# A change to a kernel

A Trainium2 kernel in Tile. Each change is traced through the code before it is run; then its result is given, and at the end why.

## The inputs

From the reference program:

~~~python
kernel_name = 'mk_seq_preln_d1_jaxref_r8_dd3721'
_drawn_inputs = setup_inputs
def setup_inputs(seed: int=0):
    np.random.seed(seed)
    _w = jnp.asarray
    def _L0_attn_setup():
        import jax, jax.numpy as jnp
        import numpy as np
        B, L, D_IN, D_OUT, H, WIN = (1, 256, 128, 128, 16, 64)
        D_H = D_OUT // H
        key = jax.random.key(seed)
        ks = jax.random.split(key, 5)
        s = 0.02
        return {'x': jax.random.normal(ks[0], (B, L, D_IN), dtype=jnp.float32), 'Wq': jax.random.normal(ks[1], (D_IN, D_OUT), dtype=jnp.float32) * s, 'Wk': jax.random.normal(ks[2], (D_IN, D_OUT), dtype=jnp.float32) * s, 'Wv': jax.random.normal(ks[3], (D_IN, D_OUT), dtype=jnp.float32) * s, 'Wo': jax.random.normal(ks[4], (D_OUT, D_IN), dtype=jnp.float32) * s}
    _L0_attn_in = _L0_attn_setup()
    def _L0_ffn_setup():
        import jax, jax.numpy as jnp
        import numpy as np
        TOP_K = 2
        CAPACITY_FACTOR = 1.0
        key = jax.random.key(seed)
        ks = jax.random.split(key, 4)
        sl, bs, hs, ffn, E = (256, 8, 128, 512, 8)
        x = jax.random.normal(ks[0], (sl, bs, hs), dtype=jnp.float32)
        w_router = jax.random.normal(ks[1], (hs, E), dtype=jnp.float32) * 0.02
        w1 = jax.random.normal(ks[2], (E, hs, ffn), dtype=jnp.float32) * 0.02
        w2 = jax.random.normal(ks[3], (E, ffn, hs), dtype=jnp.float32) * 0.02
        bias = jnp.zeros((1, 1, hs), dtype=jnp.float32)
        return {'x': x, 'w_router': w_router, 'w1': w1, 'w2': w2, 'bias': bias}
    _L0_ffn_in = _L0_ffn_setup()
    _d = {'L0_attn_x': _L0_attn_in['x'], 'L0_attn_Wq': _L0_attn_in['Wq'], 'L0_attn_Wk': _L0_attn_in['Wk'], 'L0_attn_Wv': _L0_attn_in['Wv'], 'L0_attn_Wo': _L0_attn_in['Wo'], 'L0_ffn_w_router': _L0_ffn_in['w_router'], 'L0_ffn_w1': _L0_ffn_in['w1'], 'L0_ffn_w2': _L0_ffn_in['w2'], 'L0_ffn_bias': _L0_ffn_in['bias']}
    _x0 = _d['L0_attn_x']
    _d['L0_attn_x'] = jax.random.normal(jax.random.fold_in(jax.random.key(seed), 1), (8, 1024, 128), dtype=_x0.dtype)
    del _x0
    return _d
def setup_inputs(seed=0):
    import zlib
    import numpy as np
    out = dict(_drawn_inputs(seed))
    spreads = {'L0_ffn_bias': (0.0, 0.1)}
    factors = {'L0_attn_Wq': 8.0,
     'L0_attn_Wk': 8.0,
     'L0_attn_Wv': 8.0,
     'L0_attn_Wo': 7.971,
     'L0_ffn_w_router': 5.303,
     'L0_ffn_w1': 4.756,
     'L0_ffn_w2': 4.689}
    for name, (base, spread) in spreads.items():
        noise = np.random.default_rng([zlib.crc32(name.encode()), seed]).standard_normal(out[name].shape)
        drawn = base * np.exp(spread * noise) if base else spread * noise
        out[name] = jnp.asarray(drawn.astype(out[name].dtype))
    for name, factor in factors.items():
        out[name] = (out[name] * factor).astype(out[name].dtype)
    return out
~~~

## The kernel

This version passes the check below. Parts that the changes do not touch are left out, as marked.

~~~python
from contextlib import ExitStack
import concourse.bass as bass
import concourse.tile as tile
from concourse import mybir
from concourse.masks import make_identity
from concourse._compat import with_exitstack
F32 = mybir.dt.float32
BF16 = mybir.dt.bfloat16
I32 = mybir.dt.int32
AF = mybir.ActivationFunctionType
ALU = mybir.AluOpType
AX = mybir.AxisListType
PSUM = bass.MemoryType.PSUM
DRAM = bass.MemoryType.DRAM
P = 128
D = 128
H = 16
DH = D // H
WIN = 64
E = 8
TOP_K = 2
FFN = 512
W = D + 4
EPS = 1e-5
NEG = -1.0e30
NQ = 4
PE_, DVE_, ACT_, POOL_ = (
    mybir.EngineType.PE, mybir.EngineType.DVE, mybir.EngineType.Activation,
    mybir.EngineType.Pool,
)
def bc(ap, n):
    return ap.unsqueeze(2).to_broadcast([ap.shape[0], ap.shape[1], n])
def bc_mid(ap, n):
    return ap.unsqueeze(1).to_broadcast([ap.shape[0], n, ap.shape[1]])
def run(steps, n=None):
    while n is None or n > 0:
        if next(steps, steps) is steps:
            break
        n = None if n is None else n - 1
# ... lines 40 to 53 left out
):
    nc = tc.nc
    B, L, _ = x.shape
    NJ = L // P
    NT = B * NJ
    T = B * L
    CAP = TOP_K * T // E
    NSLOT = E * CAP
    NS = CAP // P
    NW = 2 * NJ
    LP = L + WIN
    HALF = L // 2
    KB = WIN + 32
    SCALE = DH ** -0.5
    const = ctx.enter_context(tc.tile_pool(name="const", bufs=1))
    big = ctx.enter_context(tc.tile_pool(name="big", bufs=1))
    wpool = ctx.enter_context(tc.tile_pool(name="wpool", bufs=2))
    dram = ctx.enter_context(tc.tile_pool(name="dram", bufs=1, space=DRAM))
    xb = dram.tile([NSLOT, W], F32, tag="xb", name="xb")
    acc = dram.tile([T + CAP, D], F32, tag="acc", name="acc")
    def apart(put, group):
        tc.declare_no_dep(put.ins, group=group, reason="no two of them write one row")
        tc.add_to_no_dep_group(group, put.ins)
    def load_w(e):
        w1_sb = wpool.tile([P, FFN], F32, tag="w1", name=f"w1_{e}")
        w2_sb = wpool.tile([P, FFN // P, D], F32, tag="w2", name=f"w2_{e}")
        nc.sync.dma_start(out=w1_sb, in_=w1[e])
        nc.sync.dma_start(out=w2_sb, in_=w2[e].rearrange("(c p) d -> p c d", p=P))
        return w1_sb, w2_sb
    ident = const.tile([P, P], F32, tag="ident", name="ident")
    with ExitStack() as ph:
        c1 = ph.enter_context(tc.tile_pool(name="c1", bufs=1))
        xr = ph.enter_context(tc.tile_pool(name="xr", bufs=5))
        a1 = ph.enter_context(tc.tile_pool(name="a1", bufs=1))
        a2 = ph.enter_context(tc.tile_pool(name="a2", bufs=2))
        a3 = ph.enter_context(tc.tile_pool(name="a3", bufs=3))
        ps_u = ph.enter_context(tc.tile_pool(name="ps_u", bufs=3, space=PSUM))
        ps_t = ph.enter_context(tc.tile_pool(name="ps_t", bufs=2, space=PSUM))
        ph.enter_context(tc.manual_schedule(engines={PE_, DVE_, ACT_, POOL_}))
        xrow = {}
        def load_x(b):
            if b < B:
                xrow[b] = xr.tile([P, NJ, D], F32, tag="x", name=f"x_{b}")
                x_b = x[b].rearrange("(j p) d -> p j d", p=P)
                for half in (slice(0, 4), slice(4, 8)) if b == 0 else (slice(0, 8),):
                    nc.sync.dma_start(out=xrow[b][:, half], in_=x_b[:, half])
        load_x(0)
        wq_in = c1.tile([P, D], F32, tag="wqi", name="wq_in")
        wk_in = c1.tile([P, D], F32, tag="wki", name="wk_in")
        wv_sb = c1.tile([P, D], F32, tag="wv", name="wv_sb")
        wo_sb = c1.tile([P, D], F32, tag="wo", name="wo_sb")
        wr_sb = c1.tile([P, E], F32, tag="wr", name="wr_sb")
        bias_sb = c1.tile([P, D], F32, tag="bias", name="bias_sb")
# ... lines 107 to 114 left out
        m32 = c1.tile([32, 4 * P + 2 * KB], F32, tag="m32", name="m32")
# ... lines 116 to 119 left out
        nc.gpsimd.memset(m32, 0.0)
        def select(t, cmp, base, pattern, mult):
            nc.gpsimd.affine_select(
                out=t, in_=t, compare_op=cmp, fill=NEG, base=base,
                pattern=pattern, channel_multiplier=mult,
            )
# ... lines 126 to 132 left out
        i32s = c1.tile([P, 32], F32, tag="i32s", name="i32s")
# ... lines 134 to 136 left out
        i32 = c1.tile([P, 8, 32], BF16, tag="i32", name="i32")
        nc.vector.tensor_copy(i32, bc_mid(i32s, 8))
        i32f = c1.tile([32, 4, 32], F32, tag="i32f", name="i32f")
        nc.vector.tensor_copy(i32f, bc_mid(i32s[0:32], 4))
        selr = c1.tile([P, 4], F32, tag="selr", name="selr")
        nc.vector.tensor_tensor(selr, i32s[:, 0:4], i32s[:, 4:8], ALU.add)
        nc.vector.tensor_tensor(selr, selr, i32s[:, 8:12], ALU.add)
        sel = c1.tile([P, 4, P], BF16, tag="sel", name="sel")
        nc.vector.tensor_scalar(sel, bc(selr, P), -1.0, None, ALU.mult)
        ident_b = c1.tile([P, P], BF16, tag="identb", name="ident_b")
        nc.vector.tensor_copy(ident_b, ident)
        padq = c1.tile([P, 4, 32], BF16, tag="padq", name="padq")
        nc.vector.tensor_copy(padq, bc(i32s[:, 0:4], 32))
        ms = c1.tile([P, 4, KB], BF16, tag="ms", name="ms")
        mt = c1.tile([P, 2, 2, P], BF16, tag="mt", name="mt")
        padk = c1.tile([P, 4, KB], BF16, tag="padk", name="padk")
        def masks():
            pmk = ps_u.tile([P, 2, 512], F32, tag="u", name="pmk")
# ... lines 155 to 165 left out
        wq_sb = c1.tile([P, D], F32, tag="wq", name="wq_sb")
        wk_sb = c1.tile([P, D], F32, tag="wk", name="wk_sb")
        for t_sb, t_in in ((wq_sb, wq_in), (wk_sb, wk_in)):
            nc.scalar.copy(
                t_sb.rearrange("p (g d r) -> p g d r", g=NQ, r=4),
                t_in.rearrange("p (g r d) -> p g d r", g=NQ, r=4),
            )
        lt = c1.tile([P, P], F32, tag="lt", name="lt")
        ones = c1.tile([P, P], F32, tag="ones", name="ones")
        rev = c1.tile([P, E], F32, tag="rev", name="rev")
        first_slot = c1.tile([P, E], F32, tag="fs", name="first_slot")
        tok = c1.tile([P, NT], F32, tag="tok", name="tok")
        zeros = c1.tile([P, NS, W], F32, tag="zeros", name="zeros")
        cnt = [
            c1.tile([P, NJ + 1, E], F32, tag=f"cnt{i}", name=f"cnt{i}") for i in range(2)
        ]
        last_cnt = None
        def late_constants():
            nc.gpsimd.memset(lt, 1.0)
            nc.gpsimd.affine_select(
                out=lt, in_=lt, compare_op=ALU.is_gt, fill=0.0, base=0,
                pattern=[[1, P]], channel_multiplier=-1,
            )
            nc.gpsimd.memset(ones, 1.0)
            for e in range(E):
                nc.gpsimd.memset(rev[:, e : e + 1], float(E - e))
                nc.gpsimd.memset(first_slot[:, e : e + 1], float(e * CAP))
            tok_i = c1.tile([P, NT], I32, tag="toki", name="tok_i")
            nc.gpsimd.iota(tok_i, pattern=[[P, NT]], base=0, channel_multiplier=1)
            nc.gpsimd.tensor_copy(tok, tok_i)
            nc.gpsimd.memset(zeros, 0.0)
            slot_i = c1.tile([P, NS], I32, tag="sloti", name="slot_i")
            nc.gpsimd.iota(slot_i, pattern=[[1, NS]], base=T, channel_multiplier=NS)
            nc.gpsimd.tensor_copy(zeros[:, :, W - 1], slot_i)
            nc.gpsimd.memset(cnt[1][:, NJ, :], 0.0)
        def clear_xb(e):
            nc.scalar.dma_start(
                out=xb[e * CAP : (e + 1) * CAP, :].rearrange("(p n) d -> p n d", p=P), in_=zeros
            )
        kt_b, kbd_b, qbd_b, xnt_b, mx_b = [], [], [], [], []
        for i in range(2):
            xnt_b.append(a1.tile([P, LP], F32, tag=f"xnt{i}", name=f"xnt{i}"))
            kt_b.append(a1.tile([P, LP], F32, tag=f"kt{i}", name=f"kt{i}"))
            kbd_b.append(a1.tile([P, 4, HALF + WIN], F32, tag=f"kbd{i}", name=f"kbd{i}"))
            qbd_b.append(a1.tile([P, 4, HALF], F32, tag=f"qbd{i}", name=f"qbd{i}"))
            mx_b.append(a1.tile([P, 4, 32], BF16, tag=f"mx{i}", name=f"mx{i}"))
            nc.gpsimd.memset(xnt_b[i][:, 0:WIN], 0.0)
            nc.gpsimd.memset(kt_b[i][:, 0:WIN], 0.0)
        vbd_b = [
            a1.tile([P, 4, NQ, 4, 32], F32, tag=f"vbd{k}", name=f"vbd{k}") for k in range(4)
        ]
        obd = a1.tile([P, 4, 32], F32, tag="obd", name="obd")
        nc.gpsimd.memset(obd, 0.0)
        for r in range(4):
            nc.gpsimd.memset(obd[:, r, DH * r : DH * (r + 1)], 1.0)
        def constant_parts(i):
            nc.gpsimd.memset(kbd_b[i], 0.0)
            nc.gpsimd.memset(qbd_b[i], 0.0)
            nc.gpsimd.memset(mx_b[i], 0.0)
            nc.gpsimd.memset(vbd_b[2 * i], 0.0)
            nc.gpsimd.memset(vbd_b[2 * i + 1], 0.0)
        def inv_sqrt(v, name, on):
            y = a2.tile(list(v.shape), F32, tag=f"ln_y{v.shape[1]}", name=f"y_{name}")
            t = a2.tile(list(v.shape), F32, tag=f"ln_t{v.shape[1]}", name=f"t_{name}")
            yi = y.bitcast(I32)
            nc.vector.tensor_scalar(yi, v.bitcast(I32), 1, None, ALU.logical_shift_right)
            nc.vector.tensor_scalar(yi, yi, -1, 0x5F3759DF, ALU.mult, ALU.add)
            on.tensor_scalar(v, v, -0.5, None, ALU.mult)
            for i in range(3):
                on.tensor_tensor(t, y, y, ALU.mult)
                on.tensor_tensor(t, t, v, ALU.mult)
                if on is nc.vector:
                    on.scalar_tensor_tensor(
                        v if i == 2 else y, t, 1.5, y, op0=ALU.add, op1=ALU.mult
                    )
                else:
                    on.tensor_scalar(t, t, 1.5, None, ALU.add)
                    on.tensor_tensor(v if i == 2 else y, t, y, ALU.mult)
        def layernorm(src, dst, name, own="", rows_on=nc.gpsimd):
            n = src.shape[1]
            s = a2.tile([P, n], F32, tag="ln_s" + own, name=f"s_{name}")
            nc.vector.tensor_reduce(out=s, in_=src, axis=AX.X, op=ALU.add)
            nc.vector.tensor_scalar(s, s, 1.0 / D, None, ALU.mult)
            rows_on.tensor_tensor(dst, src, bc(s, D), ALU.subtract)
            yield
            sq = a1.tile([P, D], F32, tag="ln_sq", name=f"sq_{name}")
            r = a2.tile([P, n], F32, tag="ln_r" + own, name=f"r_{name}")
            for j in range(n):
                nc.scalar.activation(sq, dst[:, j], AF.Square, accum_out=r[:, j : j + 1])
            yield
            nc.vector.tensor_scalar(r, r, 1.0 / D, EPS, ALU.mult, ALU.add)
            inv_sqrt(r, name, rows_on)
            rows_on.tensor_tensor(dst, dst, bc(r, D), ALU.mult)
        def transpose_tiles(src, dst, name):
            n = src.shape[1]
            pt = ps_t.tile([P, 4, P], F32, tag="pt", name=f"tp_{name}")
            for k in range(n):
                nc.tensor.transpose(pt[:, k, :], src[:, k, :], ident)
            nc.vector.tensor_copy(dst, pt[:, 0:n].rearrange("p k t -> p (k t)"))
        xns, qts, units, ctxs = {}, {}, {}, {}
        def normalise(b):
            xn = xns[b] = a2.tile([P, NJ, D], F32, tag="xn", name=f"xn_{b}")
            yield from layernorm(xrow[b], xn, f"a{b}")
            yield
        def normalise_half(b, i):
            if i == 0:
                xns[b] = a2.tile([P, NJ, D], F32, tag="xn", name=f"xn_{b}")
            half = slice(4 * i, 4 * i + 4)
            yield from layernorm(
                xrow[b][:, half], xns[b][:, half], f"a{b}_{i}", f"_{4 * i}", nc.vector
            )
            yield
        def turn(b, i):
            transpose_tiles(
                xns[b][:, 4 * i : 4 * i + 4],
                xnt_b[b % 2][:, WIN + i * HALF : WIN + (i + 1) * HALF], f"x{b}_{i}",
            )
        def queries_keys(b, i):
            if i == 0:
                qts[b] = a2.tile([P, L], F32, tag="qt", name=f"qt_{b}")
            xnt, qt, kt = xnt_b[b % 2], qts[b], kt_b[b % 2]
            cols = slice(i * HALF, (i + 1) * HALF)
            pcols = slice(WIN + i * HALF, WIN + (i + 1) * HALF)
            pq = ps_t.tile([P, 512], F32, tag="pt", name=f"pq_{b}_{i}")
            nc.tensor.matmul(pq, lhsT=wq_sb, rhs=xnt[:, pcols], start=True, stop=True)
            nc.vector.tensor_scalar(qt[:, cols], pq, SCALE, None, ALU.mult)
            pk = ps_t.tile([P, 512], F32, tag="pt", name=f"pk_{b}_{i}")
            nc.tensor.matmul(pk, lhsT=wk_sb, rhs=xnt[:, pcols], start=True, stop=True)
            nc.vector.tensor_copy(kt[:, pcols], pk)
        def diagonal(vbd):
            return bass.AP(
                tensor=vbd.tensor, offset=vbd.offset,
                ap=[list(vbd.ap[0]), list(vbd.ap[1]), [32 + DH, 4], [1, DH]],
            )
        def values(b, i):
            xnt = xnt_b[b % 2]
            pv = ps_t.tile([P, 4, D], F32, tag="pt", name=f"pv_{b}_{i}")
            for k in range(4):
                w0 = (4 * i + k) * 64
                nc.tensor.matmul(
                    pv[:, k, :], lhsT=xnt[:, w0 : w0 + P], rhs=wv_sb, start=True, stop=True
                )
            vbd = vbd_b[i].rearrange("p k g r c -> p (k g) (r c)")
            nc.scalar.copy(
                diagonal(vbd), pv.rearrange("p k (g r d) -> p (k g) r d", g=NQ, r=4)
            )
        def steps_of(*calls):
            for call, *args in calls:
                call(*args)
                yield
        def prepare(b):
            return steps_of(
                (turn, b, 0), (turn, b, 1), (queries_keys, b, 0), (queries_keys, b, 1),
                *((values, b, i) for i in range(4)),
            )
        def spread(b, i):
            qt, kt, qbd, kbd = qts[b], kt_b[b % 2], qbd_b[i], kbd_b[i]
            for r in range(4):
                nc.sync.dma_start(
                    out=qbd[r::4, r, :], in_=qt[r::4, i * HALF : (i + 1) * HALF]
                )
                nc.sync.dma_start(
                    out=kbd[r::4, r, :], in_=kt[r::4, i * HALF : (i + 1) * HALF + WIN]
                )
        def quad(g):
            return slice(32 * g, 32 * (g + 1))
        def scores(b, j):
            c0 = (j % 4) * P
            qt, kbd, mxs = qts[b], kbd_b[j // 4], mx_b[j % 2]
            mx = a2.tile([P, NQ, 4], F32, tag="mx", name=f"mx_{b}_{j}")
            for u in range(2):
                units[u] = ps_u.tile([P, 2, 512], F32, tag="u", name=f"s_{b}_{j}_{u}")
            def place(g, qs):
                return units[g // 2][qs, g % 2, 0 : 4 * KB].rearrange("p (r k) -> p r k", r=4)
            for g in range(NQ):
                nc.tensor.matmul(
                    place(g, slice(0, P)),
                    lhsT=i32[quad(g), 0:4, :].rearrange("p n q -> p (n q)"), rhs=ms[quad(g)],
                    start=True, stop=False, skip_group_check=True, tile_position=(32 * g, 0),
                )
            if j == 0:
                for g in range(NQ):
                    nc.tensor.matmul(
                        place(g, slice(0, P)),
                        lhsT=padq[quad(g)].rearrange("p n q -> p (n q)"), rhs=padk[quad(g)],
                        start=False, stop=False, skip_group_check=True,
                        tile_position=(32 * g, 0),
                    )
            for blk in range(4):
                for g in range(NQ):
                    q0 = j * P + 32 * blk
                    nc.tensor.matmul(
                        place(g, slice(32 * blk, 32 * (blk + 1))),
                        lhsT=qt[quad(g), q0 : q0 + 32],
                        rhs=kbd[quad(g), :, c0 + 32 * blk : c0 + 32 * blk + KB],
                        start=False, stop=True, skip_group_check=True,
                        tile_position=(32 * g, 32 * blk),
                    )
            for u in range(2):
                nc.vector.tensor_reduce(
                    out=mx[:, 2 * u : 2 * u + 2, :],
                    in_=units[u][:, :, 0 : 4 * KB].rearrange("p g (r k) -> p g r k", r=4),
                    axis=AX.X, op=ALU.max,
                )
            hi, mid, lo = (mxs[:, :, 4 * k : 4 * k + 4] for k in range(3))
            rest = a2.tile([P, NQ, 4], F32, tag="mxr", name=f"mxr_{b}_{j}")
            nc.vector.tensor_copy(hi, mx)
            nc.vector.tensor_tensor(rest, mx, hi, ALU.subtract)
            nc.vector.tensor_copy(mid, rest)
            nc.vector.tensor_tensor(lo, rest, mid, ALU.subtract)
        def turn_max(b, j):
            pm = ps_t.tile([P, P], BF16, tag="pt", name=f"pm_{b}_{j}")
            nc.tensor.transpose(pm, mx_b[j % 2].rearrange("p g c -> p (g c)"), ident_b)
            mxt = a2.tile([P, 2, 64], BF16, tag="mxt", name=f"mxt_{b}_{j}")
            nc.scalar.copy(mxt.rearrange("p w q -> p (w q)"), pm)
            return mxt
        def probs(b, j, mxt):
            kt, qbd = kt_b[b % 2], qbd_b[j // 4]
            pr = a2.tile([P, NQ, 2, 4, 64], F32, tag="pr", name=f"pr_{b}_{j}")
            for u in range(2):
                units[u] = ps_u.tile([P, 2, 2, 4, 64], F32, tag="u", name=f"t_{b}_{j}_{u}")
            for hq in range(2):
                for g in range(NQ):
                    to = units[g // 2][:, g % 2, :, :, 32 * hq : 32 * (hq + 1)]
                    if j:
                        nc.tensor.matmul(
                            to, lhsT=mt[quad(g), 0, hq, :],
                            rhs=i32[quad(g)].rearrange("p (w r) q -> p w r q", w=2),
                            start=hq == 0, stop=False, skip_group_check=True,
                            tile_position=(32 * g, 0),
                        )
                        continue
                    for w in range(2):
                        nc.tensor.matmul(
                            to[:, w], lhsT=mt[quad(g), 1 - w, hq, :], rhs=i32[quad(g), 0:4],
                            start=hq == 0 and w == 0, stop=False, skip_group_check=True,
                            tile_position=(32 * g, 0),
                        )
            for w in range(2):
                q0 = j * P + 64 * w
                c0 = q0 % HALF
                for g in range(NQ):
                    nc.tensor.matmul(
                        units[g // 2][:, g % 2, w], lhsT=kt[quad(g), q0 : q0 + P],
                        rhs=qbd[quad(g), :, c0 : c0 + 64],
                        start=False, stop=False, skip_group_check=True,
                        tile_position=(32 * g, 0),
                    )
            for r in range(4):
                for g in range(NQ):
                    nc.tensor.matmul(
                        units[g // 2][:, g % 2, :, r, :], lhsT=sel[quad(g), r, :],
                        rhs=mxt[quad(g)], start=False, stop=True, skip_group_check=True,
                        tile_position=(32 * g, 0),
                    )
            for u in range(2):
                nc.scalar.activation(pr[:, 2 * u : 2 * u + 2], units[u], AF.Exp)
            return pr
        def attend(b, j, pr, ctT):
            vbd = vbd_b[j // 2]
            av = ps_t.tile([P, 2, P], F32, tag="pt", name=f"av_{b}_{j}")
            for w in range(2):
                for i in range(2):
                    for r in range(4):
                        for g in range(NQ):
                            nc.tensor.matmul(
                                av[quad(g), i, 64 * w : 64 * (w + 1)],
                                lhsT=obd[:, r, :] if i else vbd[:, 2 * (j % 2) + w, g, r, :],
                                rhs=pr[:, g, w, r, :], start=r == 0, stop=r == 3,
                                skip_group_check=True, tile_position=(0, 32 * g),
                            )
            rd = a3.tile([P, P], F32, tag="rd", name=f"rd_{b}_{j}")
            nc.vector.reciprocal(rd, av[:, 1])
            nc.vector.tensor_tensor(ctT[:, j * P : (j + 1) * P], av[:, 0], rd, ALU.mult)
        pieces = [0]
        def finish(b, j0, j1, last=False):
            nonlocal last_cnt
            n, name = j1 - j0, f"{b}_{j0}"
            fours = [(i, min(4, n - i)) for i in range(0, n, 4)]
            ctT, rows = ctxs[b][:, j0 * P : j1 * P], xrow[b][:, j0:j1]
            tiles = slice(b * NJ + j0, b * NJ + j1)
            own = "" if n == NJ else f"_{j0}"
            def tall(tag):
                return a1.tile([P, n * P], F32, tag=tag + own, name=f"{tag}_{name}")
            def small(tag, *shape, dtype=F32):
                pool = a1 if own else a2
                return pool.tile([P, n, *shape], dtype, tag=tag + own, name=f"{tag}_{name}")
            for i, m in fours:
                po = ps_t.tile([P, 4, D], F32, tag="pt", name=f"po_{name}_{i}")
                for k in range(m):
                    nc.tensor.matmul(
                        po[:, k, :], lhsT=ctT[:, (i + k) * P : (i + k + 1) * P],
                        rhs=wo_sb, start=True, stop=True,
                    )
                nc.vector.tensor_tensor(rows[:, i : i + m], po[:, 0:m], rows[:, i : i + m], ALU.add)
                yield
            xe2 = small("xn2", W)
            xn2 = xe2[:, :, 0:D]
            yield from layernorm(rows, xn2, f"f{name}", own, nc.vector if last else nc.gpsimd)
            nc.gpsimd.tensor_copy(xe2[:, :, D + 3], tok[:, tiles])
            yield
            xT2 = tall("xT2")
            for i, m in fours:
                transpose_tiles(xn2[:, i : i + m], xT2[:, i * P : (i + m) * P], f"r{name}_{i}")
                yield
            def keep():
                t0 = b * L + j0 * P
                nc.sync.dma_start(
                    out=acc[t0 : t0 + n * P, :].rearrange("(j p) d -> p j d", p=P), in_=rows
                )
            if not last:
                nc.gpsimd.tensor_tensor(rows, rows, bc_mid(bias_sb, n), ALU.add)
                keep()
            plg = ps_t.tile([P, NJ, E], F32, tag="pt", name=f"plg_{name}")[:, 0:n]
            for j in range(n):
                nc.tensor.matmul(
                    plg[:, j, :], lhsT=xT2[:, j * P : (j + 1) * P], rhs=wr_sb,
                    start=True, stop=True,
                )
            lmx = small("lmx")
            nc.vector.tensor_reduce(out=lmx, in_=plg, axis=AX.X, op=ALU.max)
            pe = small("pe", E)
            nc.vector.tensor_tensor(pe, plg, bc(lmx, E), ALU.subtract)
            nc.scalar.activation(pe, pe, AF.Exp)
            yield
            lsum = small("lsum")
            nc.vector.tensor_reduce(out=lsum, in_=pe, axis=AX.X, op=ALU.add)
            nc.vector.reciprocal(lsum, lsum)
            nc.vector.tensor_tensor(pe, pe, bc(lsum, E), ALU.mult)
            hot = []
            for k in range(TOP_K):
                top = xe2[:, :, D + k]
                nc.vector.tensor_reduce(out=top, in_=pe, axis=AX.X, op=ALU.max)
                rk = small(f"rk{k}", E)
                nc.vector.tensor_tensor(rk, pe, bc(top, E), ALU.is_equal)
                nc.vector.tensor_tensor(rk, rk, bc_mid(rev, n), ALU.mult)
                r1 = xe2[:, :, D + 2] if k == 0 else small("r1")
                nc.vector.tensor_reduce(out=r1, in_=rk, axis=AX.X, op=ALU.max)
# ... lines 504 to 517 left out
            pc = ps_t.tile([P, 2, NJ * E], F32, tag="pt", name=f"pc_{name}")
# ... lines 519 to 575 left out
        tiles = [(b, j) for b in range(B) for j in range(NJ)]
# ... lines 577 to 579 left out
        rest = normalise_half(0, 1)
        run(rest, 1)
        behind = [
            (rest, iter((2,))),
            (
                steps_of(
                    (turn, 0, 1), (queries_keys, 0, 1), (spread, 0, 1),
                    *((values, 0, i) for i in (1, 2, 3)),
                ),
                iter((0, 3, 1, 1, 1)),
            ),
            (normalise(1), iter((0, 0, 1, 1, 1))),
        ]
        todo = None
        for i, (b, j) in enumerate(tiles):
            end = b == B - 1
            if j == 0:
                ctxs[b] = a2.tile([P, L], F32, tag="ctx", name=f"ctx_{b}")
                load_x(b + 3)
                spread(b, 1) if b else None
                if not end:
                    pace = (0, 1, 1, 2, 1, 1, 0, 1, 0, 1) if b else (0, 0, 0, 0, 2, 2, 1, 1, 1, 1)
                    behind.append((prepare(b + 1), iter(pace)))
                if b + 2 < B:
                    behind.append((normalise(b + 2), iter((0, 0, 0, 0, 0, 1, 1, 2))))
                if b:
                    pace = (1, 1, 1, 1, 1, 0, 2, 1, 1, 1, 1, 1, 1, 1) + (2,) * 4
                    if b >= B - 2:
                        pace = (1, 2, 1, 1, 0, 2, 1, 2, 1, 2, 2, 3, 3, 3)
                    behind.append((finish(b - 1, 0, NJ), iter(pace)))
            if j == (5 if b else 6) and not end:
                spread(b + 1, 0)
            if b == 0 and j:
                clear_xb(j - 1)
            if b == 0 and j == NJ - 1:
                clear_xb(j)
                nc.scalar.dma_start(
                    out=acc[T:, :].rearrange("(p n) d -> p n d", p=P), in_=zeros[:, :, 0:D]
                )
            if i + 1 < len(tiles):
                scores(*tiles[i + 1])
            if todo is not None:
                attend(*todo)
            if end and j == 4:
                behind.append((finish(b, 0, 4, True), iter((1, 2, 1, 1))))
            if end and j == 6:
                behind.append((finish(b, 4, 6, True), iter((1, 1))))
            todo = (b, j, probs(b, j, mxt), ctxs[b])
            if i + 1 < len(tiles):
                mxt = turn_max(*tiles[i + 1])
            for steps, pace in behind:
                run(steps, next(pace, 0))
        attend(*todo)
        behind = [steps for steps, pace in behind] + [finish(B - 1, 6, NJ, True)]
        while behind:
            behind = [steps for steps in behind if next(steps, steps) is not steps]
    NG = CAP // 512
    NC = FFN // P
    with ExitStack() as ph:
        f2 = ph.enter_context(tc.tile_pool(name="f2", bufs=2))
        f3 = ph.enter_context(tc.tile_pool(name="f3", bufs=3))
        f4 = ph.enter_context(tc.tile_pool(name="f4", bufs=8))
        ps_tr = ph.enter_context(tc.tile_pool(name="ps_tr", bufs=2, space=PSUM))
        ps_h = ph.enter_context(tc.tile_pool(name="ps_h", bufs=4, space=PSUM))
        ps_y = ph.enter_context(tc.tile_pool(name="ps_y", bufs=2, space=PSUM))
        ws, xes, gates, dests = {}, {}, {}, {}
        def load_e(e):
            ws[e] = load_w(e)
            xe = f2.tile([P, NS, W], F32, tag="xe", name=f"xe_{e}")
            nc.sync.dma_start(
                out=xe, in_=xb[e * CAP : (e + 1) * CAP, :].rearrange("(p n) d -> p n d", p=P)
            )
            xes[e] = xe
        def route_e(e):
            g0, g1, r0, tk = (xes[e][:, :, D + i] for i in range(4))
            gt = f4.tile([P, NS], F32, tag="gt", name=f"gt_{e}")
            first = f2.tile([P, NS], F32, tag="first", name=f"first_{e}")
            dest = f4.tile([P, NS], I32, tag="dest", name=f"dest_{e}")
            nc.vector.tensor_scalar(first, r0, float(E - e), None, ALU.is_equal)
            nc.vector.tensor_tensor(gt, g0, g1, ALU.subtract)
            nc.vector.tensor_tensor(gt, gt, first, ALU.mult)
            nc.vector.tensor_tensor(gt, gt, g1, ALU.add)
            nc.vector.tensor_copy(dest, tk)
            gates[e], dests[e] = gt, dest
        def stage_t(e, g):
            pt = ps_tr.tile([P, 4, P], F32, tag="tr", name=f"xt_{e}_{g}")
            for k in range(4):
                nc.tensor.transpose(pt[:, k, :], xes[e][:, 4 * g + k, 0:D], ident)
            xt = f3.tile([P, 512], F32, tag="xt", name=f"xts_{e}_{g}")
            nc.vector.tensor_copy(xt, pt.rearrange("p k t -> p (k t)"))
            return xt
        def stage_h(e, g, xt):
            hT = f3.tile([P, NC, 512], F32, tag="hT", name=f"hT_{e}_{g}")
            for c in range(NC):
                hp = ps_h.tile([P, 512], F32, tag="h", name=f"hp_{e}_{g}_{c}")
                nc.tensor.matmul(
                    hp, lhsT=ws[e][0][:, c * P : (c + 1) * P], rhs=xt, start=True, stop=True
                )
                nc.scalar.activation(hT[:, c, :], hp, AF.Gelu_apprx_tanh)
            return hT
        def stage_y(e, g, hT):
            yp = ps_y.tile([P, 4, D], F32, tag="y", name=f"yp_{e}_{g}")
# ... lines 682 to 687 left out
            ye = f4.tile([P, 4, D], F32, tag="ye", name=f"ye_{e}_{g}")
# ... lines 689 to 724 left out
_INS = [
# ... lines 726 to 728 left out
_OUTS = [((8, 1024, 128), "float32")]
def kernel(**inputs):
# ... lines 731 to 737 left out
    for name in _INS:
        a = _np.ascontiguousarray(inputs[name])
        arrays[f"in_{name}_dram"] = a
        args.append(nc.dram_tensor(f"in_{name}_dram", a.shape, _mybir.dt.from_np(a.dtype), kind="ExternalInput").ap())
    for i, (shape, dtype) in enumerate(_OUTS):
        dt = _mybir.dt.from_np(_np.dtype(dtype))
        args.append(nc.dram_tensor(f"out_{i}_dram", shape, dt, kind="ExternalOutput").ap())
# ... lines 745 to 750 left out
~~~

## The check

Each version is built for the chip and then run in the instruction-level simulator with its race detector on. The run must end, and the outputs must be finite and agree with the reference within bounds. A version can fail by a data race, a semaphore race, a deadlock, NaN or inf, wrong values, a read of memory that it has not written, or a refusal by the build. The simulator fills memory that was never written with NaN and refuses most reads of bytes that still belong to an earlier tile. Tile gives a tile its slot at its first write; tiles of one tag take their slots in the order in which the code first writes them, while other ready work may be reordered; a deadlock over slots is found when the kernel is built.

## Change 1, to the kernel above

~~~diff
--- before.py
+++ after.py
@@ -208,7 +208,7 @@
             kt_b.append(a1.tile([P, LP], F32, tag=f"kt{i}", name=f"kt{i}"))
             kbd_b.append(a1.tile([P, 4, HALF + WIN], F32, tag=f"kbd{i}", name=f"kbd{i}"))
             qbd_b.append(a1.tile([P, 4, HALF], F32, tag=f"qbd{i}", name=f"qbd{i}"))
-            mx_b.append(a1.tile([P, 4, 32], BF16, tag=f"mx{i}", name=f"mx{i}"))
+            mx_b.append(a1.tile([P, NQ, 32], F32, tag=f"mx{i}", name=f"mx{i}"))
             nc.gpsimd.memset(xnt_b[i][:, 0:WIN], 0.0)
             nc.gpsimd.memset(kt_b[i][:, 0:WIN], 0.0)
         vbd_b = [
@@ -241,44 +241,58 @@
                 else:
                     on.tensor_scalar(t, t, 1.5, None, ALU.add)
                     on.tensor_tensor(v if i == 2 else y, t, y, ALU.mult)
-        def layernorm(src, dst, name, own="", rows_on=nc.gpsimd):
+        def center(src, dst, name, on):
             n = src.shape[1]
-            s = a2.tile([P, n], F32, tag="ln_s" + own, name=f"s_{name}")
+            s = a2.tile([P, n], F32, tag=f"ln_s{n}", name=f"s_{name}")
             nc.vector.tensor_reduce(out=s, in_=src, axis=AX.X, op=ALU.add)
             nc.vector.tensor_scalar(s, s, 1.0 / D, None, ALU.mult)
-            rows_on.tensor_tensor(dst, src, bc(s, D), ALU.subtract)
+            on.tensor_tensor(dst, src, bc(s, D), ALU.subtract)
+        def squares(rows, r, name):
+            sq = a1.tile([P, D], F32, tag="ln_sq", name=f"sq_{name}")
+            for j in range(rows.shape[1]):
+                nc.scalar.activation(sq, rows[:, j], AF.Square, accum_out=r[:, j : j + 1])
+        def scale(r, name, on, *parts):
+            nc.vector.tensor_scalar(r, r, 1.0 / D, EPS, ALU.mult, ALU.add)
+            inv_sqrt(r, name, on)
+            for rows, cols in parts:
+                on.tensor_tensor(rows, rows, bc(r[:, cols], D), ALU.mult)
+        def layernorm(src, dst, name, on):
+            n = src.shape[1]
+            center(src, dst, name, on)
             yield
-            sq = a1.tile([P, D], F32, tag="ln_sq", name=f"sq_{name}")
-            r = a2.tile([P, n], F32, tag="ln_r" + own, name=f"r_{name}")
-            for j in range(n):
-                nc.scalar.activation(sq, dst[:, j], AF.Square, accum_out=r[:, j : j + 1])
+            r = a2.tile([P, n], F32, tag=f"ln_r{n}", name=f"r_{name}")
+            squares(dst, r, name)
             yield
-            nc.vector.tensor_scalar(r, r, 1.0 / D, EPS, ALU.mult, ALU.add)
-            inv_sqrt(r, name, rows_on)
-            rows_on.tensor_tensor(dst, dst, bc(r, D), ALU.mult)
-        def transpose_tiles(src, dst, name):
+            scale(r, name, on, (dst, slice(0, n)))
+        def transpose_tiles(src, dst, name, copy=nc.vector.tensor_copy):
             n = src.shape[1]
             pt = ps_t.tile([P, 4, P], F32, tag="pt", name=f"tp_{name}")
             for k in range(n):
                 nc.tensor.transpose(pt[:, k, :], src[:, k, :], ident)
-            nc.vector.tensor_copy(dst, pt[:, 0:n].rearrange("p k t -> p (k t)"))
+            copy(dst, pt[:, 0:n].rearrange("p k t -> p (k t)"))
         xns, qts, units, ctxs = {}, {}, {}, {}
+        pairs = {}
         def normalise(b):
             xn = xns[b] = a2.tile([P, NJ, D], F32, tag="xn", name=f"xn_{b}")
-            yield from layernorm(xrow[b], xn, f"a{b}")
+            if b < 3:
+                yield from layernorm(xrow[b], xn, f"a{b}", nc.gpsimd)
+            else:
+                center(xrow[b], xn, f"a{b}", nc.gpsimd)
+                yield
+                pairs[b - 3] = a2.tile([P, 2 * NJ], F32, tag="ln_rr", name=f"rr_{b}")
+                squares(xn, pairs[b - 3][:, NJ:], f"a{b}")
             yield
         def normalise_half(b, i):
             if i == 0:
                 xns[b] = a2.tile([P, NJ, D], F32, tag="xn", name=f"xn_{b}")
             half = slice(4 * i, 4 * i + 4)
-            yield from layernorm(
-                xrow[b][:, half], xns[b][:, half], f"a{b}_{i}", f"_{4 * i}", nc.vector
-            )
+            yield from layernorm(xrow[b][:, half], xns[b][:, half], f"a{b}_{i}", nc.vector)
             yield
         def turn(b, i):
             transpose_tiles(
                 xns[b][:, 4 * i : 4 * i + 4],
                 xnt_b[b % 2][:, WIN + i * HALF : WIN + (i + 1) * HALF], f"x{b}_{i}",
+                nc.scalar.copy if b else nc.vector.tensor_copy,
             )
         def queries_keys(b, i):
             if i == 0:
@@ -288,7 +302,7 @@
             pcols = slice(WIN + i * HALF, WIN + (i + 1) * HALF)
             pq = ps_t.tile([P, 512], F32, tag="pt", name=f"pq_{b}_{i}")
             nc.tensor.matmul(pq, lhsT=wq_sb, rhs=xnt[:, pcols], start=True, stop=True)
-            nc.vector.tensor_scalar(qt[:, cols], pq, SCALE, None, ALU.mult)
+            nc.scalar.mul(qt[:, cols], pq, SCALE)
             pk = ps_t.tile([P, 512], F32, tag="pt", name=f"pk_{b}_{i}")
             nc.tensor.matmul(pk, lhsT=wk_sb, rhs=xnt[:, pcols], start=True, stop=True)
             nc.vector.tensor_copy(kt[:, pcols], pk)
@@ -329,10 +343,11 @@
                 )
         def quad(g):
             return slice(32 * g, 32 * (g + 1))
+        def upper(mx):
+            return mx.rearrange("p g c -> p (g c)").bitcast(BF16)[:, 1::2]
         def scores(b, j):
             c0 = (j % 4) * P
-            qt, kbd, mxs = qts[b], kbd_b[j // 4], mx_b[j % 2]
-            mx = a2.tile([P, NQ, 4], F32, tag="mx", name=f"mx_{b}_{j}")
+            qt, kbd, mx = qts[b], kbd_b[j // 4], mx_b[j % 2]
             for u in range(2):
                 units[u] = ps_u.tile([P, 2, 512], F32, tag="u", name=f"s_{b}_{j}_{u}")
             def place(g, qs):
@@ -363,19 +378,19 @@
                     )
             for u in range(2):
                 nc.vector.tensor_reduce(
-                    out=mx[:, 2 * u : 2 * u + 2, :],
+                    out=mx[:, 2 * u : 2 * u + 2, 0:4],
                     in_=units[u][:, :, 0 : 4 * KB].rearrange("p g (r k) -> p g r k", r=4),
                     axis=AX.X, op=ALU.max,
                 )
-            hi, mid, lo = (mxs[:, :, 4 * k : 4 * k + 4] for k in range(3))
-            rest = a2.tile([P, NQ, 4], F32, tag="mxr", name=f"mxr_{b}_{j}")
-            nc.vector.tensor_copy(hi, mx)
-            nc.vector.tensor_tensor(rest, mx, hi, ALU.subtract)
-            nc.vector.tensor_copy(mid, rest)
-            nc.vector.tensor_tensor(lo, rest, mid, ALU.subtract)
+            top = upper(mx).rearrange("p (g c) -> p g c", g=NQ)
+            for k in range(2):
+                part = slice(4 * k, 4 * k + 4)
+                nc.vector.tensor_tensor(
+                    mx[:, :, 4 * k + 4 : 4 * k + 8], mx[:, :, part], top[:, :, part], ALU.subtract
+                )
         def turn_max(b, j):
             pm = ps_t.tile([P, P], BF16, tag="pt", name=f"pm_{b}_{j}")
-            nc.tensor.transpose(pm, mx_b[j % 2].rearrange("p g c -> p (g c)"), ident_b)
+            nc.tensor.transpose(pm, upper(mx_b[j % 2]), ident_b)
             mxt = a2.tile([P, 2, 64], BF16, tag="mxt", name=f"mxt_{b}_{j}")
             nc.scalar.copy(mxt.rearrange("p w q -> p (w q)"), pm)
             return mxt
@@ -425,31 +440,42 @@
             vbd = vbd_b[j // 2]
             av = ps_t.tile([P, 2, P], F32, tag="pt", name=f"av_{b}_{j}")
             for w in range(2):
-                for i in range(2):
-                    for r in range(4):
-                        for g in range(NQ):
-                            nc.tensor.matmul(
-                                av[quad(g), i, 64 * w : 64 * (w + 1)],
-                                lhsT=obd[:, r, :] if i else vbd[:, 2 * (j % 2) + w, g, r, :],
-                                rhs=pr[:, g, w, r, :], start=r == 0, stop=r == 3,
-                                skip_group_check=True, tile_position=(0, 32 * g),
-                            )
+                for r in range(4):
+                    for g in range(NQ):
+                        nc.tensor.matmul(
+                            av[quad(g), 0, 64 * w : 64 * (w + 1)],
+                            lhsT=vbd[:, 2 * (j % 2) + w, g, r, :], rhs=pr[:, g, w, r, :],
+                            start=r == 0, stop=r == 3,
+                            skip_group_check=True, tile_position=(0, 32 * g),
+                        )
+            for r in range(4):
+                for g in range(NQ):
+                    nc.tensor.matmul(
+                        av[quad(g), 1, :], lhsT=obd[:, r, :], rhs=pr[:, g, :, r, :],
+                        start=r == 0, stop=r == 3,
+                        skip_group_check=True, tile_position=(0, 32 * g),
+                    )
             rd = a3.tile([P, P], F32, tag="rd", name=f"rd_{b}_{j}")
             nc.vector.reciprocal(rd, av[:, 1])
             nc.vector.tensor_tensor(ctT[:, j * P : (j + 1) * P], av[:, 0], rd, ALU.mult)
-        pieces = [0]
+        pieces, whole = [0], {}
         def finish(b, j0, j1, last=False):
             nonlocal last_cnt
             n, name = j1 - j0, f"{b}_{j0}"
             fours = [(i, min(4, n - i)) for i in range(0, n, 4)]
             ctT, rows = ctxs[b][:, j0 * P : j1 * P], xrow[b][:, j0:j1]
             tiles = slice(b * NJ + j0, b * NJ + j1)
-            own = "" if n == NJ else f"_{j0}"
-            def tall(tag):
-                return a1.tile([P, n * P], F32, tag=tag + own, name=f"{tag}_{name}")
             def small(tag, *shape, dtype=F32):
-                pool = a1 if own else a2
-                return pool.tile([P, n, *shape], dtype, tag=tag + own, name=f"{tag}_{name}")
+                if last:
+                    return a1.tile(
+                        [P, n, *shape], dtype, tag=f"{tag}_{j0}", name=f"{tag}_{name}"
+                    )
+                if (tag, b) not in whole:
+                    whole[tag, b] = a2.tile(
+                        [P, NJ, *shape], dtype, tag=tag, name=f"{tag}_{name}"
+                    )
+                return whole[tag, b][:, j0:j1]
+            on = nc.vector if last else nc.gpsimd
             for i, m in fours:
                 po = ps_t.tile([P, 4, D], F32, tag="pt", name=f"po_{name}_{i}")
                 for k in range(m):
@@ -461,10 +487,20 @@
                 yield
             xe2 = small("xn2", W)
             xn2 = xe2[:, :, 0:D]
-            yield from layernorm(rows, xn2, f"f{name}", own, nc.vector if last else nc.gpsimd)
+            if n == NJ:
+                center(rows, xn2, f"f{name}", on)
+                yield
+                r = pairs.pop(b)
+                squares(xn2, r[:, 0:NJ], f"f{name}")
+                yield
+                scale(r, f"f{name}", on, (xn2, slice(0, NJ)), (xns[b + 3], slice(NJ, 2 * NJ)))
+            else:
+                yield from layernorm(rows, xn2, f"f{name}", on)
             nc.gpsimd.tensor_copy(xe2[:, :, D + 3], tok[:, tiles])
             yield
-            xT2 = tall("xT2")
+            xT2 = a1.tile(
+                [P, n * P], F32, tag=f"xT2_{j0}" if last else f"xT2_{n}", name=f"xT2_{name}"
+            )
             for i, m in fours:
                 transpose_tiles(xn2[:, i : i + m], xT2[:, i * P : (i + m) * P], f"r{name}_{i}")
                 yield
@@ -473,9 +509,6 @@
                 nc.sync.dma_start(
                     out=acc[t0 : t0 + n * P, :].rearrange("(j p) d -> p j d", p=P), in_=rows
                 )
-            if not last:
-                nc.gpsimd.tensor_tensor(rows, rows, bc_mid(bias_sb, n), ALU.add)
-                keep()
             plg = ps_t.tile([P, NJ, E], F32, tag="pt", name=f"plg_{name}")[:, 0:n]
             for j in range(n):
                 nc.tensor.matmul(
@@ -488,6 +521,9 @@
             nc.vector.tensor_tensor(pe, plg, bc(lmx, E), ALU.subtract)
             nc.scalar.activation(pe, pe, AF.Exp)
             yield
+            if not last:
+                nc.gpsimd.tensor_tensor(rows, rows, bc_mid(bias_sb, n), ALU.add)
+                keep()
             lsum = small("lsum")
             nc.vector.tensor_reduce(out=lsum, in_=pe, axis=AX.X, op=ALU.add)
             nc.vector.reciprocal(lsum, lsum)
@@ -588,7 +624,8 @@
                 ),
                 iter((0, 3, 1, 1, 1)),
             ),
-            (normalise(1), iter((0, 0, 1, 1, 1))),
+            (normalise(1), iter((0, 1, 1, 1))),
+            (normalise(2), iter((0, 0, 0, 0, 1, 1, 1))),
         ]
         todo = None
         for i, (b, j) in enumerate(tiles):
@@ -598,15 +635,10 @@
                 load_x(b + 3)
                 spread(b, 1) if b else None
                 if not end:
-                    pace = (0, 1, 1, 2, 1, 1, 0, 1, 0, 1) if b else (0, 0, 0, 0, 2, 2, 1, 1, 1, 1)
+                    pace = (0, 1, 1, 1, 2, 1, 0, 1, 0, 1) if b else (0, 0, 0, 0, 2, 2, 1, 1, 1, 1)
                     behind.append((prepare(b + 1), iter(pace)))
-                if b + 2 < B:
-                    behind.append((normalise(b + 2), iter((0, 0, 0, 0, 0, 1, 1, 2))))
-                if b:
-                    pace = (1, 1, 1, 1, 1, 0, 2, 1, 1, 1, 1, 1, 1, 1) + (2,) * 4
-                    if b >= B - 2:
-                        pace = (1, 2, 1, 1, 0, 2, 1, 2, 1, 2, 2, 3, 3, 3)
-                    behind.append((finish(b - 1, 0, NJ), iter(pace)))
+            if j == 6 and b + 3 < B:
+                behind.append((normalise(b + 3), iter((1, 1))))
             if j == (5 if b else 6) and not end:
                 spread(b + 1, 0)
             if b == 0 and j:
@@ -620,10 +652,19 @@
                 scores(*tiles[i + 1])
             if todo is not None:
                 attend(*todo)
+            if j == 0 and 1 <= b <= 5:
+                pace = (1, 2, 1, 1, 0, 2, 1, 1)
+                pace += (2, 2, 3, 3, 2) if b == 5 else (1, 1, 1, 1, 1, 2, 1, 1, 2, 1)
+                behind.append((finish(b - 1, 0, NJ), iter(pace)))
+            if j == 4 and b in (5, 6):
+                behind.append((finish(b, 0, 4), iter((2, 1, 1, 0, 1, 1, 2, 1, 2, 1, 1, 2))))
+            if j == 0 and b in (6, 7):
+                pace = (2, 1, 1, 0, 1, 1, 2, 1, 2, 2, 2) if b == 6 else (2, 1, 1, 1, 1, 2, 1, 4)
+                behind.append((finish(b - 1, 4, NJ), iter(pace)))
             if end and j == 4:
-                behind.append((finish(b, 0, 4, True), iter((1, 2, 1, 1))))
+                behind.append((finish(b, 0, 4, True), iter((2, 2, 1, 1))))
             if end and j == 6:
-                behind.append((finish(b, 4, 6, True), iter((1, 1))))
+                behind.append((finish(b, 4, 6, True), iter((2, 1))))
             todo = (b, j, probs(b, j, mxt), ctxs[b])
             if i + 1 < len(tiles):
                 mxt = turn_max(*tiles[i + 1])
~~~

### Trace

1. The hunks, in order.
   - `mx_b` becomes F32 `[P, NQ, 32]`.
   - `layernorm` is split into `center`, `squares` and `scale`, with tags `ln_s{n}`, `ln_r{n}`. `transpose_tiles` gains `copy`.
   - `normalise(b)` for b >= 3 stops after the squares and leaves them in `pairs[b - 3]`, tag `ln_rr`, `[P, 16]`.
   - `turn` and the pq scaling move to ScalarE.
   - `upper` is a bf16 view of the high halves. `scores` writes mx columns 0:4, 4:8, 8:12. `turn_max` transposes the view.
   - `attend` merges the denominators over w.
   - `small` for non-last pieces returns slices of one a2 tile per batch (`whole`). xT2 tags change.
   - `finish` scales `xns[b + 3]` together with its own rows. The bias add and `keep` move one segment later.
   - Paces change, and batches 5 and 6 are finished in halves.

2. Max split. `upper` takes bf16 elements 1, 3, 5, ..., the high half of each fp32. k=0 writes columns 4:8 = mx minus its truncation; k=1 writes 8:12 = that rest minus its truncation. Inputs and output are disjoint, and both inputs are in SBUF from partition 0. The transpose reads 128 bf16 columns at step 2, inside the row of 256. Columns 12:32 come from `nc.gpsimd.memset(mx_b[i], 0.0)`. Column 4k + r keeps the place that `sel` expects. Three truncated 8-bit parts carry about 24 bits of the max. This closes.

3. `attend`. Could the denominator's start clear bits that the numerators need? av is 2 x 128 x 4 = 1024 bytes, one bank. The Trainium skill's PSUM page says a first matmul clears bits, not data, over the bank's quadrant. Each (w, quadrant) numerator group has run r = 0..3 before the next start in that quadrant, so nothing still has to accumulate. `pr[:, g, :, r, :]` has 2 x 64 = 128 columns, as many as `av[quad(g), 1, :]`. Closed.

4. `pairs`. normalise(3) is appended at (0,6) with pace (1,1): center at (0,6), squares into columns 8:16 at (0,7). finish(0) starts at (1,0); cumulative segments are 1, 3, 4, 5 at j = 0..3. Segment 4 pops `pairs[0]` and fills 0:8, and segment 5 at (1,3) scales xn2 and `xns[3]`. turn(3, 0) is in prepare(3), at (2,1). The last case is normalise(7) at (4,6) and finish(4) at (5,0). All sixteen columns are written before `scale` reads them.

5. Tag xn, bufs=2. xns[3] is first written at (0,6) into the slot of xns[1], whose readers, turn(1,0) and turn(1,1), run at (0,4). Later, xns[b+3] at (b,6) needs xns[b+1], turned at (b,1) and (b,2). normalise(2) starts at (0,4), after turn(0,1) at (0,1). Closed.

6. Tag x, bufs=5. x_7 is loaded at (4,0) into the slot of x_2. finish(2) starts at (3,0); its first eight paces sum to 1+2+1+1+0+2+1+1 = 9. Segments for n = 8: two po, center, squares, scale and copy, two transposes, exp, then bias add and keep as segment 9. It falls at (3,7), ahead of the load.

7. Tag xn2 and the other `whole` tags, a2 with bufs=2. In steady state finish(b) takes the slot of finish(b-2). The pace has 8 + 10 = 18 entries, summing to 9 + 12 = 21, so it spans two batches and one more tile pair. finish(0): (1,0) to (3,1). finish(2) first writes xn2 in segment 3, at (3,1), and finish(0) stands earlier in `behind`. finish(4) likewise writes at (5,1), where finish(2) has its index 17. This fits, with nothing to spare.

8. The halves, same tag. finish(6, 0, 4) starts at (6,4) with pace 2, so center writes xn2 of batch 6 there. It needs the slot of batch 4. finish(4) has the quickened tail (2,2,3,3,2), whose index 12 is (6,4): 21 segments by then, earlier in the list. Fits.

9. finish(5, 0, 4) starts at (5,4), pace 2: po, then center, so `whole["xn2", 5]` is first written at (5,4). Batches 3 and 4 hold the two slots, so batch 3 must be released. Which tail has finish(3)? It is appended at b = 4, and `(2, 2, 3, 3, 2) if b == 5` does not apply. Its cumulative count is 9 at (4,7), then 10, 11, 12, 13, 14 at (5,0) to (5,4), and 16, 17, 18, 20, 21 at (5,5) to (6,1). At the write it has run 14 segments.

10. Is finish longer than 14 segments, with xe2 used after that? The tail of `finish` is partly left out. The printed lines bear on it. The earlier pace ran 14 segments by index 13 and was then given `(2,) * 4` more. The new tails reach 21 for whole batches and the halves' paces reach 15, which matches 8 + 13 and 6 + 9 segments, one per tile in the remainder. xe2 holds the W-wide rows with gates, rank and token, the layout of `xb`, so the late segments that put rows into `xb` read it.

11. Can reordering rescue it? The phase runs under `manual_schedule(engines={PE_, DVE_, ACT_, POOL_})`, so those engines keep the code's order. `center` for batch 5 writes xn2 on gpsimd (`on` is `nc.gpsimd` as `last` is False). Batch 3's remaining segments come later in the code, on those same engines. The write would wait for a release whose accessors queue behind it: a cycle over slots.

12. Remaining places. ln_r4 lives from segment 3 to 4 of one half, within two buffers. ScalarE may read PSUM for `turn` and pq. xT2_4 and xT2_8 are separate tags, each read within a few segments. `ln_rr` holds one live tile at a time. No further fault appears.

13. Weighing. Step 9 is fixed by the paces on every schedule, provided finish has more than 14 segments and its late ones touch a `whole` tile, as step 10 infers. The tail of batch 4 was shortened for exactly this need while that of batch 3 was not. The forecast is a slot deadlock found at build; the doubt is the unprinted tail of `finish`.

Verdict before the run: it deadlocks (chance of passing: 22 in 100).

### Result

The version deadlocked.

~~~text
DeadlockException: Deadlock detected!
Tile w1_2_10645 (needed by I-10647, InstDMACopy from kernel.py::80) is waiting for a slot of tag 'w1' of pool 'wpool' (bufs=2); all of that tag's slots are held by w1_0_10386, w1_1_10427.
Tile w2_2_10646 (needed by I-10648, InstDMACopy from kernel.py::81) is waiting for a slot of tag 'w2' of pool 'wpool' (bufs=2); all of that tag's slots are held by w2_0_10387, w2_1_10428.
Tile xn2_5_0_6992 (needed by I-6996, InstTensorTensor from kernel.py::249) is waiting for a slot of tag 'xn2' of pool 'a2' (bufs=2); all of that tag's slots are held by xn2_3_0_5319, xn2_4_0_6538.
Tile s_6_0_1_7321 (needed by I-7324, InstMatmult from kernel.py::356) is waiting for a slot of tag 'u' of pool 'ps_u' (bufs=3); all of that tag's slots are held by s_6_0_0_7320, t_5_6_0_7240, t_5_6_1_7241.
If the tiles on a line above must be live at the same time, raise bufs= for their tag or give some of them another tag.
  line 786, in kernel: with _tile.TileContext(nc) as tc:
~~~

## Trying a fix

Step 9 found this: `xn2_5_0`, first written by `center` at (5,4), wants the slot of `xn2_3_0`, whose `finish(3)` has run 14 of 21 paced segments; `xn2_4_0` holds the other. A repair must give batch 3 the quick tail too. The `u` and `w1`/`w2` lines likely follow.

~~~diff
--- before.py
+++ after.py
@@ -655,5 +655,5 @@
             if j == 0 and 1 <= b <= 5:
                 pace = (1, 2, 1, 1, 0, 2, 1, 1)
-                pace += (2, 2, 3, 3, 2) if b == 5 else (1, 1, 1, 1, 1, 2, 1, 1, 2, 1)
+                pace += (2, 2, 3, 3, 2) if b in (4, 5) else (1, 1, 1, 1, 1, 2, 1, 1, 2, 1)
                 behind.append((finish(b - 1, 0, NJ), iter(pace)))
             if j == 4 and b in (5, 6):
~~~

finish(3) now reaches 11, 13, 16, 19 and 21 segments at (5,0) to (5,4), and stands before finish(5, 0, 4) in `behind`, so its accessors precede the write of `xn2_5_0`. finish(4) has the same distance to finish(6, 0, 4). The counts of batch 4 still come later. The risk is an unprinted segment that shares a single buffer or the two `pt` slots, or a fault that the deadlock hid; both look small. Chance of passing: 85 in 100.

The patched version passed the check.

The run confirms that batch 3's tail was the fault: the build finds no deadlock and the check passes, though the patched version was not run on a chip. The patch cures the fault and gives up only the even spread of finish(3)'s later segments. "A repair must give batch 3 the quick tail too" is too strong: a later start of `finish(5, 0, 4)` would also move the write. That the counts of batch 4 come later rests on left-out lines.

## Why change 1 failed

Tile frees a slot only after the last use of the tile that holds it, and the manually scheduled engines keep the code's order, so a first write that finds all of its tag's slots held waits forever when the holders' last uses come behind it in such an engine's order. Before the change, xn2 of batch 5 came from a whole-batch finish started at (6,0). It was first written at (6,1), where finish(3) stands earlier in `behind` and reaches its last pace entry.

On a chip. The build stops while the instructions are being ordered, so no program exists and nothing reaches a chip.

The trace in hindsight. The forecast was right, and step 9 decided it; step 11's cycle fits the message. Step 10, "the halves' paces reach 15", is false for one: finish(6, 4, NJ) has 2+1+1+1+1+2+1+4 = 13; the other three sum to 15. Step 1 is too broad where it moves `turn` to ScalarE: for batch 0 the copy stays on `nc.vector.tensor_copy`, which does not touch the verdict. Step 10 rests on left-out lines for the length of finish and its late use of xe2. The result settles that doubt as far as xn2 of batch 3 being still held at that write. The patched version passed, so no second fault lay behind this one for the check.

To carry over. When a change under manual scheduling moves a first write earlier or a last use later, recount for each tag where each first write falls in the code's order, and whether the last use of the tile whose slot it takes can be reached without passing that write.
